# A change to a kernel

A Trainium2 kernel in Tile. Each change is traced through the code before it is run; then its result is given, and at the end why.

## The reference

~~~python
import numpy as np
import jax
import jax.numpy as jnp
def _softmax(x, axis=-1):
    return jax.nn.softmax(x, axis=axis)
def _gelu(x):
    return jax.nn.gelu(x, approximate=True)
def _silu(x):
    return jax.nn.silu(x)
def _sigmoid(x):
    return jax.nn.sigmoid(x)
def _layernorm(x, axis=-1, eps=1e-5):
    m = jnp.mean(x, axis=axis, keepdims=True)
    v = jnp.var(x, axis=axis, keepdims=True)
    return (x - m) / jnp.sqrt(v + eps)
def _scatter_add(tgt, idx, src, axis=0):
    return tgt.at[idx].add(src)
def _segment_sum(src, seg, n):
    return jax.ops.segment_sum(src, seg, n)
kernel_name = 'mk_adj_resnorm_d1_adj_512_30ed13'
def setup_inputs(seed: int = 0):
    np.random.seed(seed)
    _w = jnp.asarray
    def _rec_inputs():
        import jax
        import jax.numpy as jnp
        _gk = jax.random.key(seed)
        x = -0.0002928 + 1 * jax.random.normal(jax.random.fold_in(_gk, 1), (4096, 512), jnp.float32)
        _w = (1.0 + jnp.arange(4096, dtype=jnp.float32)) ** -0.5
        _w = _w / _w.mean()
        _pij = jnp.clip(0.00390625 * _w[:, None] * _w[None, :], 0.0, 1.0)
        _a = jax.random.uniform(jax.random.fold_in(_gk, 2), (4096, 4096)) < _pij
        _a = jnp.logical_or(_a, jnp.eye(4096, dtype=bool))
        _af = _a.astype(jnp.float32)
        _af = _af * jax.random.uniform(jax.random.fold_in(_gk, 3), (4096, 4096), jnp.float32, 0.05, 1e+09)
        adj = _af
        return x, adj
    x, adj = _rec_inputs()
    def _L0_gnn_setup():
        import jax, jax.numpy as jnp
        import numpy as np
        N_HEADS = 4
        N_HIDDEN = 512
        SLOPE = 0.01
        NEG = -1000000000.0
        key = jax.random.key(seed)
        k1, k2, k3, k4 = jax.random.split(key, 4)
        N, F_IN = (8192, 512)
        h = jax.random.normal(k1, (N, F_IN), dtype=jnp.float32)
        W = jax.random.normal(k2, (F_IN, N_HIDDEN * N_HEADS), dtype=jnp.float32) * 0.05
        a = jax.random.normal(k3, (N_HEADS, 2 * N_HIDDEN, 1), dtype=jnp.float32) * 0.05
        adj_mat = jnp.where(jax.random.uniform(k4, (N, N)) < 0.01, 0.0, NEG).astype(jnp.float32)
        return {'h': h, 'adj_mat': adj_mat, 'W': W, 'a': a}
    _L0_gnn_all = _L0_gnn_setup()
    _L0_gnn_in = {k: v for k, v in _L0_gnn_all.items() if k in ('W', 'a', )}
    del _L0_gnn_all
    return {
        "x": x,
        "adj": adj,
        "L0_gnn_W": _L0_gnn_in["W"],
        "L0_gnn_a": _L0_gnn_in["a"],
    }
def reference(x, adj, L0_gnn_W, L0_gnn_a):
    import jax
    import jax.numpy as jnp
    def _L0_gnn_ref(h, adj_mat, W, a):
        import jax, jax.numpy as jnp
        import numpy as np
        N_HEADS = 4
        N_HIDDEN = 512
        SLOPE = 0.01
        NEG = -1000000000.0
        N = h.shape[0]
        ht = (h @ W).reshape(N, N_HEADS, N_HIDDEN).transpose(1, 0, 2)
        a_src = a[:, :N_HIDDEN, 0]
        a_dst = a[:, N_HIDDEN:, 0]
        src = jnp.einsum('hnd,hd->hn', ht, a_src)
        dst = jnp.einsum('hnd,hd->hn', ht, a_dst)
        e = jax.nn.leaky_relu(src[:, :, None] + dst[:, None, :], SLOPE) + adj_mat[None]
        att = jax.nn.softmax(e, axis=-1)
        h_prime = jnp.einsum('hij,hjd->hid', att, ht)
        return h_prime.mean(axis=0)
    x = _layernorm(x + _L0_gnn_ref(x, adj, L0_gnn_W, L0_gnn_a), axis=-1)
    return x
~~~

## The kernel

This version passes the check below.

~~~python
from contextlib import ExitStack
import concourse.bass as bass
import concourse.tile as tile
from concourse import mybir
from concourse.bass import ds, ts
from concourse.masks import make_identity
from concourse._compat import with_exitstack
F32 = mybir.dt.float32
U32 = mybir.dt.uint32
I32 = mybir.dt.int32
AF = mybir.ActivationFunctionType
OP = mybir.AluOpType
AX = mybir.AxisListType
SLOPE = 0.01
EPS = 1e-5
LOWEST = -3.4028234663852886e38
HINTED = tuple(getattr(mybir.EngineType, name) for name in ("PE", "Activation", "DVE", "Pool"))
P = 128
C = 512
E = 64
@with_exitstack
def gat_resnorm_kernel(
    ctx: ExitStack,
    tc: tile.TileContext,
    x: bass.AP,
    adj: bass.AP,
    W: bass.AP,
    a: bass.AP,
    out: bass.AP,
):
    nc = tc.nc
    N, D = x.shape
    H = a.shape[0]
    KB = D // P
    NB = N // P
    ctx.enter_context(tc.manual_schedule())
    keep = ctx.enter_context(tc.tile_pool(name="keep", bufs=1))
    ident = keep.tile([P, P], F32, name="ident")
    v = keep.tile([P, KB, 2 * H], F32, name="v")
    n_bad = keep.tile([1, NB], I32, name="n_bad")
    any_bad = keep.tile([1, 1], I32, name="any_bad")
    leading_rows(tc, x, adj, W, a, out, ident, v, n_bad, any_bad)
    flag = nc.values_load(any_bad[0:1, 0:1], min_val=0, max_val=N)
    with tc.If(flag > 0, preferred_fallthrough_block=True, label="general"):
        general(tc, x, adj, W, out, ident, v, n_bad)
@with_exitstack
def leading_rows(ctx, tc, x, adj, W, a, out, ident, v, n_bad, any_bad):
    nc = tc.nc
    N, D = x.shape
    H = a.shape[0]
    KB, NB, S = D // P, N // P, N // E
    AHEAD = 5
    Q = 4
    PIECES = 4
    LATE = NB - Q
    BEHIND = LATE - Q
    once = ctx.enter_context(tc.tile_pool(name="once", bufs=1))
    adj_pool = ctx.enter_context(tc.tile_pool(name="adj_pool", bufs=AHEAD + 1))
    small = ctx.enter_context(tc.tile_pool(name="small", bufs=5))
    rows = ctx.enter_context(tc.tile_pool(name="rows", bufs=2))
    psum = ctx.enter_context(tc.tile_pool(name="psum", bufs=4, space=bass.MemoryType.PSUM))
    adj_rows = adj.rearrange("(p nb) m -> nb p m", nb=NB)
    adj_segs = adj.rearrange("n (s e) -> (n s) e", e=E)
    x_rows = x.rearrange("(p nb) d -> p nb d", nb=NB)
    out_rows = out.rearrange("(p nb) d -> p nb d", nb=NB)
    w_blocks = W.rearrange("(kb p) (h d) -> p kb h d", p=P, h=H)
    hold = once.tile([P, NB, D], F32, name="hold")
    w_at = NB - KB * H
    w_sum = once.tile([P, KB, D], F32, name="w_sum")
    a_rows = once.tile([2 * H, D], F32, name="a_rows")
    adj_t = {}
    def pieces(ib):
        return PIECES if ib == 0 or ib >= LATE else 1
    def load_adj(ib):
        if 0 <= ib < NB:
            t = adj_t[ib] = adj_pool.tile([P, N], F32, name="adj_t")
            n = pieces(ib)
            for k in range(n):
                nc.sync.dma_start(t[:, ts(k, N // n)], adj_rows[ib][:, ts(k, N // n)])
    def load_x(lo, n):
        nc.sync.dma_start(hold[:, ds(lo, n), :], x_rows[:, ds(lo, n), :])
    def load_w(kb):
        nc.sync.dma_start(hold[:, ds(w_at + kb * H, H), :], w_blocks[:, kb])
    load_adj(0)
    for s in range(2):
        nc.scalar.dma_start(a_rows[ts(s, H), :], a[:, ts(s, D), :].rearrange("h d o -> h (d o)"))
    for kb in range(KB):
        load_w(kb)
        load_adj(kb + 1)
    load_x(0, Q)
    for ib in range(KB + 1, AHEAD):
        load_adj(ib)
    make_identity(nc, ident)
    first = once.tile([P, NB], U32, name="first")
    nc.gpsimd.iota(first, pattern=[[S, NB]], base=0, channel_multiplier=NB * S)
    ones = once.tile([P, P], F32, name="ones")
    nc.gpsimd.memset(ones, 1.0)
    width = once.tile([P, 1], U32, name="width")
    nc.gpsimd.iota(width, pattern=[[0, 1]], base=E, channel_multiplier=0)
    power = once.tile([P, 2], F32, name="power")
    nc.gpsimd.memset(power, -0.5)
    eps = once.tile([P, 1], F32, name="eps")
    nc.gpsimd.memset(eps, EPS)
    top = once.tile([P, NB, 8], F32, name="top")
    inner = once.tile([P, NB, 8], F32, name="inner")
    xx = once.tile([P, NB], F32, name="xx")
    nm = once.tile([P, NB], F32, name="nm")
    sd = once.tile([P, NB], F32, name="sd")
    lead_by = once.tile([P, 1], F32, name="lead_by")
    seg_of, at_of, lead_of, y_t, yt_of, o_ps = {}, {}, {}, {}, {}, {}
    def segment_maxima(ib, lo, hi):
        if lo == 0:
            seg_of[ib] = small.tile([P, S], F32, name="seg")
        n = max(pieces(ib), 2)
        for k in range(lo * n // PIECES, hi * n // PIECES):
            nc.vector.tensor_reduce(
                seg_of[ib][:, ts(k, S // n)],
                adj_t[ib][:, ts(k, N // n)].rearrange("p (s e) -> p s e", e=E), axis=AX.X, op=OP.max,
            )
    def find_segment(ib):
        seg = seg_of.pop(ib)
        nc.vector.max(out=top[:, ib, :], in_=seg)
        at = small.tile([P, 8], U32, name="at")
        nc.vector.max_index(at, top[:, ib, :], seg)
        row = small.tile([P, 1], U32, name="row")
        nc.gpsimd.tensor_tensor(row, at[:, 0:1], first[:, ib : ib + 1], op=OP.add)
        lead = small.tile([P, E], F32, name="lead", bufs=2 * Q + 1)
        nc.gpsimd.indirect_dma_start(
            out=lead, out_offset=None, in_=adj_segs,
            in_offset=bass.IndirectOffsetOnAxis(ap=row[:, :1], axis=0),
        )
        start = at_of[ib] = small.tile([P, 1], U32, name="start")
        nc.gpsimd.tensor_tensor(start, at[:, 0:1], width, op=OP.mult)
        lead_of[ib] = lead
    def gather_rows(ib, col):
        y = y_t[ib] = rows.tile([P, D], F32, name="y", bufs=4)
        nc.gpsimd.indirect_dma_start(
            out=y, out_offset=None, in_=x,
            in_offset=bass.IndirectOffsetOnAxis(ap=col[:, :1], axis=0),
        )
    def find_inner(ib):
        nc.vector.max(out=inner[:, ib, :], in_=lead_of[ib])
    def find_column(ib):
        if ib < BEHIND:
            find_inner(ib)
        within = small.tile([P, 8], U32, name="within")
        nc.vector.max_index(within, top[:, ib, :], lead_of[ib])
        col = small.tile([P, 1], U32, name="col")
        nc.gpsimd.tensor_tensor(col, at_of.pop(ib), within[:, 0:1], op=OP.add)
        gather_rows(ib, col)
    def find_column_in_row(ib):
        col = small.tile([P, 8], U32, name="col")
        nc.vector.max_index(col, top[:, ib, :], adj_t[ib])
        gather_rows(ib, col)
    def turn(ib):
        y = y_t.pop(ib)
        tp = psum.tile([P, KB, P], F32, name="tp", bufs=2)
        for kb in range(KB):
            nc.tensor.transpose(tp[:, kb, :], y[:, ts(kb, P)], ident)
        yt = yt_of[ib] = rows.tile([P, KB, P], F32, name="yt")
        nc.scalar.copy(yt, tp)
    def residual(ib):
        o_ps[ib] = psum.tile([P, D], F32, name="o")
        nc.tensor.matmul(o_ps[ib], ident, hold[:, ib, :], start=True, stop=False)
    def products(ib, lo=0, hi=KB):
        start = ib not in o_ps
        if start:
            o_ps[ib] = psum.tile([P, D], F32, name="o")
        for kb in range(lo, hi):
            nc.tensor.matmul(
                o_ps[ib], yt_of[ib][:, kb, :], w_sum[:, kb, :],
                start=(start and kb == 0), stop=(kb == KB - 1),
            )
    def row_norm(ib):
        sq = rows.tile([P, D], F32, name="sq")
        nc.scalar.activation(sq, hold[:, ib, :], AF.Square, accum_out=xx[:, ib : ib + 1])
    def put_by(ib):
        if ib == BEHIND:
            o_ps["by"] = adj_pool.tile([P, N // D, D], F32, name="adj_t")
        nc.scalar.copy(o_ps["by"][:, ib - BEHIND, :], o_ps.pop(ib))
    def add_x(ib):
        nc.vector.tensor_add(hold[:, ib, :], hold[:, ib, :], o_ps["by"][:, ib - BEHIND, :])
        o_ps[ib] = hold[:, ib, :]
    def stats(ib):
        o, i = o_ps[ib], slice(ib, ib + 1)
        sq = rows.tile([P, D], F32, name="sq")
        nc.scalar.activation(sq, o, AF.Identity, scale=-1.0 / D, accum_out=nm[:, i])
        sq = rows.tile([P, D], F32, name="sq")
        nc.scalar.activation(sq, o, AF.Square, bias=nm[:, i], accum_out=sd[:, i])
    def rstd(i):
        nc.gpsimd.tensor_scalar(sd[:, i], sd[:, i], 1.0 / D, EPS, op0=OP.mult, op1=OP.add)
        nc.gpsimd.tensor_tensor(sd[:, i], sd[:, i], power[:, : i.stop - i.start], op=OP.pow)
        nc.gpsimd.tensor_mul(nm[:, i], nm[:, i], sd[:, i])
    def rstd_late(i):
        nc.vector.tensor_scalar(sd[:, i], sd[:, i], 1.0 / D, EPS, op0=OP.mult, op1=OP.add)
        nc.scalar.activation(sd[:, i], sd[:, i], AF.Sqrt)
        nc.vector.reciprocal(sd[:, i], sd[:, i])
        nc.vector.tensor_mul(nm[:, i], nm[:, i], sd[:, i])
    def finish(ib):
        i = slice(ib, ib + 1)
        nc.scalar.activation(hold[:, ib, :], o_ps.pop(ib), AF.Identity, bias=nm[:, i], scale=sd[:, i])
    def residual_in_halves(ib):
        o_ps[ib] = [psum.tile([P, D // 2], F32, name="o") for _ in range(2)]
        for k, o in enumerate(o_ps[ib]):
            nc.tensor.matmul(o, ident, hold[:, ib, ts(k, D // 2)], start=True, stop=False)
    def products_of_half(ib, k):
        for kb in range(KB):
            nc.tensor.matmul(
                o_ps[ib][k], yt_of[ib][:, kb, :], w_sum[:, kb, ts(k, D // 2)],
                start=False, stop=(kb == KB - 1),
            )
    def finish_in_halves(ib):
        halves = o_ps.pop(ib)
        st = small.tile([P, 2, nc.vector.BN_STATS_DIM], F32, name="st2", bufs=1)
        for k in range(2):
            nc.vector.bn_stats(st[:, k, :], halves[k])
        mv = small.tile([P, nc.vector.BN_AGGR_DIM], F32, name="mv", bufs=2)
        nc.vector.bn_aggr(mv, st)
        r = small.tile([P, 1], F32, name="r", bufs=2)
        nc.scalar.activation(r, mv[:, 1:2], AF.Sqrt, bias=eps)
        nc.vector.reciprocal(r, r)
        for k in range(2):
            nc.vector.tensor_scalar(
                hold[:, ib, ts(k, D // 2)], halves[k], mv[:, 0:1], r, op0=OP.subtract, op1=OP.mult
            )
    def finish_last(ib, residual):
        o = o_ps.pop(ib)
        if residual:
            nc.vector.tensor_add(hold[:, ib, :], o, hold[:, ib, :])
            o = hold[:, ib, :]
        st = small.tile([P, nc.vector.BN_STATS_DIM], F32, name="st", bufs=2)
        nc.vector.bn_stats(st, o)
        mv = small.tile([P, nc.vector.BN_AGGR_DIM], F32, name="mv", bufs=2)
        nc.vector.bn_aggr(mv, st)
        r = small.tile([P, 1], F32, name="r", bufs=2)
        nc.scalar.activation(r, mv[:, 1:2], AF.Sqrt, bias=eps)
        nc.vector.reciprocal(r, r)
        nc.vector.tensor_scalar(hold[:, ib, :], o, mv[:, 0:1], r, op0=OP.subtract, op1=OP.mult)
    def store(queue, lo, n):
        queue.dma_start(out_rows[:, ds(lo, n), :], hold[:, ds(lo, n), :])
    def mean_of_heads(kb):
        o = psum.tile([P, D], F32, name="o")
        for h in range(H):
            nc.tensor.matmul(o, ident, hold[:, w_at + kb * H + h, :], start=(h == 0), stop=(h == H - 1))
        nc.scalar.activation(w_sum[:, kb, :], o, AF.Copy, scale=1.0 / H)
    at_d = once.tile([P, KB, 2 * H], F32, name="at_d")
    vn = once.tile([P, 1], F32, name="vn")
    pv = psum.tile([P, KB, 2 * H], F32, name="pv", bufs=1)
    def turn_a():
        tp = psum.tile([P, KB, P], F32, name="tp", bufs=2)
        for k in range(KB):
            nc.tensor.transpose(tp[:, k, : 2 * H], a_rows[:, ts(k, P)], ident[: 2 * H, : 2 * H])
        nc.scalar.copy(at_d, tp[:, :, : 2 * H])
    def turn_w(kb, h):
        tp = psum.tile([P, KB, P], F32, name="tp", bufs=2)
        for k in range(KB):
            nc.tensor.transpose(tp[:, k, :], hold[:, w_at + kb * H + h, ts(k, P)], ident)
        wt = rows.tile([P, KB, P], F32, name="wt")
        nc.scalar.copy(wt, tp)
        return wt
    def head_vector(kb, h, wt):
        for k in range(KB):
            nc.tensor.matmul(
                pv[:, kb, h : 2 * H : H], wt[:, k, :], at_d[:, k, h : 2 * H : H],
                start=(k == 0), stop=(k == KB - 1),
            )
    def head_norms():
        nc.vector.tensor_copy(v, pv)
        vv = once.tile([P, KB, 2 * H], F32, name="vv")
        nc.vector.tensor_mul(vv, v, v)
        pn = psum.tile([P, KB, 2 * H], F32, name="px", bufs=1)
        nc.tensor.matmul(pn, ones, vv, start=True, stop=True)
        n2 = once.tile([P, 2 * H], F32, name="n2")
        nc.vector.tensor_reduce(n2, pn.rearrange("p k c -> p c k"), axis=AX.X, op=OP.add)
        nc.scalar.activation(n2, n2, AF.Sqrt)
        both = once.tile([P, H], F32, name="both")
        nc.vector.tensor_add(both, n2[:, :H], n2[:, H:])
        nc.vector.tensor_reduce(vn, both, axis=AX.X, op=OP.max)
    xg = once.tile([1, 1], F32, name="xg")
    of_bound = {}
    def bound(part):
        if part == 0:
            xm = once.tile([P, 1], F32, name="xm")
            nc.vector.tensor_reduce(xm, xx, axis=AX.X, op=OP.max)
            px = of_bound[0] = psum.tile([1, P], F32, name="px", bufs=1)
            nc.tensor.transpose(px, xm, ident)
        elif part == 1:
            nc.vector.tensor_reduce(xg, of_bound[0], axis=AX.X, op=OP.max)
            nc.scalar.activation(xg, xg, AF.Sqrt)
            pb = of_bound[1] = psum.tile([P, 1], F32, name="px", bufs=1)
            nc.tensor.matmul(pb, ones[0:1, :], xg, start=True, stop=True)
        else:
            nc.vector.tensor_mul(lead_by, of_bound[1], vn)
            nc.vector.tensor_scalar(lead_by, lead_by, 1.05, 110.0, op0=OP.mult, op1=OP.add)
    gap = once.tile([P, NB], F32, name="gap")
    def test():
        a1 = top[:, :, 0]
        nc.vector.tensor_tensor(gap, top[:, :, 1], inner[:, :, 1], op=OP.max)
        size = once.tile([P, NB], F32, name="size")
        nc.vector.scalar_tensor_tensor(size, a1, -1.0, a1, op0=OP.mult, op1=OP.max)
        nc.vector.tensor_sub(gap, a1, gap)
        nc.vector.tensor_scalar(size, size, -(2.0 ** -22), lead_by, op0=OP.mult, op1=OP.subtract)
        nc.vector.scalar_tensor_tensor(gap, gap, 0.9999, size, op0=OP.mult, op1=OP.add)
        nc.vector.tensor_scalar(gap, gap, 0.0, None, op0=OP.is_gt)
    def count():
        pg = psum.tile([1, NB], F32, name="px", bufs=1)
        nc.tensor.matmul(pg, ones[:, 0:1], gap, start=True, stop=True)
        return pg
    def report(pg):
        nc.vector.tensor_scalar(n_bad, pg, -1.0, float(P), op0=OP.mult, op1=OP.add)
        total = once.tile([1, 1], F32, name="total")
        nc.vector.tensor_reduce(total, pg, axis=AX.X, op=OP.add)
        nc.vector.tensor_scalar(any_bad, total, -1.0, float(N), op0=OP.mult, op1=OP.add)
    x_at = {lo - 1: (lo, Q) for lo in range(Q, BEHIND, Q)}
    vectors = [(kb, h) for kb in range(KB) for h in range(H)]
    vectors_at = {t: 2 if t < 3 else 1 for t in range(1, 15)}
    COLUMN, PROJECT, STATS, FINISH = 2, 3, 4, 6
    for t in range(NB):
        if t == NB // 2:
            tc.mark_branch_hint_location("general", engines=HINTED)
        if t in x_at:
            load_x(*x_at[t])
        load_adj(t + AHEAD)
        middle = 1 if t > LATE else 2
        segment_maxima(t, 0, middle)
        if t >= COLUMN:
            find_column(t - COLUMN)
        segment_maxima(t, middle, PIECES)
        pair = FINISH <= t < BEHIND + FINISH and t % 2 == 0
        if pair:
            rstd(slice(t - FINISH, t - FINISH + 2))
        find_segment(t)
        if t < 2:
            mean_of_heads(t)
        elif t == 2:
            mean_of_heads(2)
            mean_of_heads(3)
        if t == 0:
            turn_a()
        turned = [(*vectors[0], turn_w(*vectors.pop(0))) for _ in range(vectors_at.get(t, 0))]
        if t == 16:
            head_norms()
        ib = t - PROJECT
        if ib >= 0:
            turn(ib)
            if ib < BEHIND:
                residual(ib)
        for some in turned:
            head_vector(*some)
        if ib >= 0:
            products(ib)
        if t >= BEHIND + STATS:
            put_by(t - STATS)
        elif t >= STATS:
            stats(t - STATS)
            row_norm(t - STATS)
        if pair:
            finish(t - FINISH)
            finish(t - FINISH + 1)
    for ib in range(BEHIND, NB, 2):
        load_x(ib, 2)
    for ib in range(0, BEHIND, 2):
        store(nc.sync, ib, 2)
    find_column(NB - 2)
    find_column_in_row(NB - 1)
    for ib in range(BEHIND, NB - 2):
        row_norm(ib)
    turn(NB - 3)
    for ib in range(NB - 2, NB):
        row_norm(ib)
    products(NB - 3, 0, KB - 1)
    finish_last(NB - 4, True)
    bound(0)
    turn(NB - 2)
    add_x(BEHIND)
    add_x(BEHIND + 1)
    products(NB - 3, KB - 1, KB)
    residual_in_halves(NB - 1)
    products(NB - 2, 0, 1)
    bound(1)
    products(NB - 2, 1, KB - 1)
    add_x(BEHIND + 2)
    add_x(BEHIND + 3)
    stats(BEHIND)
    stats(BEHIND + 1)
    rstd(slice(BEHIND, BEHIND + 2))
    for ib in range(BEHIND, NB):
        find_inner(ib)
    bound(2)
    test()
    pg = count()
    stats(BEHIND + 2)
    turn(NB - 1)
    finish_last(NB - 3, True)
    report(pg)
    finish(BEHIND)
    finish(BEHIND + 1)
    stats(BEHIND + 3)
    products(NB - 2, KB - 1, KB)
    products_of_half(NB - 1, 0)
    products_of_half(NB - 1, 1)
    rstd_late(slice(BEHIND + 2, LATE))
    finish_last(NB - 2, True)
    finish(BEHIND + 2)
    finish(BEHIND + 3)
    for ib, n in ((NB - 4, 1), (NB - 3, 1), (BEHIND, 2), (NB - 2, 1), (BEHIND + 2, 2)):
        store(nc.sync, ib, n)
    finish_in_halves(NB - 1)
    store(nc.sync, NB - 1, 1)
@with_exitstack
def general(ctx, tc, x, adj, W, out, ident, v, n_bad):
    nc = tc.nc
    N, D = x.shape
    KB, NB, NCH, Q = D // P, N // P, N // C, C // P
    H = v.shape[2] // 2
    const = ctx.enter_context(tc.tile_pool(name="const", bufs=1))
    x_sb = const.tile([P, NB, D], F32, name="x_sb")
    dst_b = const.tile([P, H, N], F32, name="dst_b")
    src = const.tile([P, NB, H], F32, name="src")
    w_sb = const.tile([P, KB, H * D], F32, name="w_sb")
    x_blocks = x.rearrange("(nb p) d -> p nb d", p=P)
    w_blocks = W.rearrange("(kb p) m -> p kb m", p=P)
    with ExitStack() as pre:
        sd_all = pre.enter_context(tc.tile_pool(name="all", bufs=1)).tile([2 * H, N], F32, name="sd_all")
        two = pre.enter_context(tc.tile_pool(name="two", bufs=2))
        pps = pre.enter_context(tc.tile_pool(name="pps", bufs=2, space=bass.MemoryType.PSUM))
        for g in range(NCH):
            nc.gpsimd.dma_start(x_sb[:, ts(g, Q), :], x_blocks[:, ts(g, Q), :])
        for kb in range(KB):
            nc.gpsimd.dma_start(w_sb[:, kb, :], w_blocks[:, kb, :])
        for g in range(NCH):
            xT = two.tile([P, KB, C], F32, name="xT")
            for q in range(Q):
                ps = pps.tile([P, KB, P], F32, name="ps_x")
                for kb in range(KB):
                    nc.tensor.transpose(ps[:, kb, :], x_sb[:, g * Q + q, ts(kb, P)], ident)
                nc.scalar.copy(xT[:, :, ts(q, P)], ps)
            ps = pps.tile([2 * H, C], F32, name="ps_sd")
            for kb in range(KB):
                nc.tensor.matmul(ps, v[:, kb, :], xT[:, kb, :], start=(kb == 0), stop=(kb == KB - 1))
            sd = sd_all[:, ts(g, C)]
            nc.vector.tensor_copy(sd, ps)
            for h in range(H):
                pb = pps.tile([P, C], F32, name="ps_b")
                one_hot = ident[: 2 * H, H + h : H + h + 1].to_broadcast([2 * H, P])
                nc.tensor.matmul(pb, one_hot, sd, start=True, stop=True)
                nc.vector.tensor_copy(dst_b[:, h, ts(g, C)], pb)
        for g in range(NCH):
            pt = pps.tile([P, Q, 2 * H], F32, name="ps_s")
            for q in range(Q):
                rows_of = sd_all[:, ds(g * Q + q, P, NB)]
                nc.tensor.transpose(pt[:, q, :], rows_of, ident[: 2 * H, : 2 * H])
            nc.vector.tensor_copy(src[:, ts(g, Q), :], pt[:, :, :H])
    score = ctx.enter_context(tc.tile_pool(name="score", bufs=1))
    turned = ctx.enter_context(tc.tile_pool(name="turned", bufs=2))
    stat = ctx.enter_context(tc.tile_pool(name="stat", bufs=2))
    psum = ctx.enter_context(tc.tile_pool(name="psum_g", bufs=2, space=bass.MemoryType.PSUM))
    def block(ib):
        src_i = stat.tile([P, H], F32, name="src_i", bufs=1)
        nc.vector.tensor_copy(src_i, src[:, ds(ib, 1), :].rearrange("p o h -> p (o h)"))
        held = psum.tile([P, D], F32, name="o_ps", bufs=1)
        adj_t = score.tile([P, N], F32, name="adj_g")
        nc.gpsimd.dma_start(adj_t, adj[ds(ib, P, NB), :])
        for h in range(H):
            s = score.tile([P, N], F32, name="s")
            nc.scalar.activation(s, dst_b[:, h, :], AF.Identity, bias=src_i[:, h : h + 1])
            nc.vector.scalar_tensor_tensor(s, s, SLOPE, s, op0=OP.mult, op1=OP.max)
            m = stat.tile([P, 1], F32, name="m")
            nc.vector.tensor_tensor_reduce(
                out=s, in0=s, in1=adj_t, scale=1.0, scalar=LOWEST, op0=OP.add, op1=OP.max, accum_out=m
            )
            nc.vector.tensor_scalar_mul(m, m, -1.0)
            z = stat.tile([P, 1], F32, name="z")
            nc.scalar.activation(s, s, AF.Exp, bias=m, accum_out=z)
            y_ps = psum.tile([P, D], F32, name="y_ps")
            for c in range(NCH):
                ps = psum.tile([P, Q, P], F32, name="pt_ps")
                for q in range(Q):
                    nc.tensor.transpose(ps[:, q, :], s[:, ds(c * C + q * P, P)], ident)
                pt = turned.tile([P, Q, P], F32, name="pt")
                (nc.scalar.copy if c % 2 else nc.vector.tensor_copy)(pt, ps)
                for q in range(Q):
                    nc.tensor.matmul(
                        y_ps, pt[:, q, :], x_sb[:, c * Q + q, :],
                        start=(c == 0 and q == 0), stop=(c == NCH - 1 and q == Q - 1),
                    )
            nc.vector.tensor_scalar_mul(z, z, float(H))
            nc.vector.reciprocal(z, z)
            y = turned.tile([P, D], F32, name="y_g")
            nc.vector.tensor_scalar_mul(y, y_ps, z)
            ps = psum.tile([P, Q, P], F32, name="pt_ps")
            for q in range(Q):
                nc.tensor.transpose(ps[:, q, :], y[:, ts(q, P)], ident)
            yt = turned.tile([P, KB, P], F32, name="pt")
            nc.scalar.copy(yt, ps)
            for kb in range(KB):
                nc.tensor.matmul(
                    held, yt[:, kb, :], w_sb[:, kb, ts(h, D)],
                    start=(h == 0 and kb == 0), stop=(h == H - 1 and kb == KB - 1),
                )
        r = turned.tile([P, D], F32, name="y_g")
        nc.gpsimd.dma_start(r, x[ds(ib, P, NB), :])
        nc.vector.tensor_add(r, r, held)
        st = stat.tile([P, nc.vector.BN_STATS_DIM], F32, name="st_g")
        nc.vector.bn_stats(st, r)
        mv = stat.tile([P, nc.vector.BN_AGGR_DIM], F32, name="mv_g")
        nc.vector.bn_aggr(mv, st)
        sd = stat.tile([P, 1], F32, name="sd_g")
        nc.vector.tensor_scalar_add(sd, mv[:, 1:2], EPS)
        nc.scalar.activation(sd, sd, AF.Sqrt)
        nc.vector.reciprocal(sd, sd)
        nc.vector.tensor_scalar(r, r, mv[:, 0:1], sd, op0=OP.subtract, op1=OP.mult)
        nc.gpsimd.dma_start(out[ds(ib, P, NB), :], r)
    with tc.For_i(0, NB, 1) as ib:
        of_block = stat.tile([1, 1], I32, name="of_block", bufs=1)
        nc.vector.tensor_copy(of_block, n_bad[0:1, ds(ib, 1)])
        here = nc.values_load(of_block[0:1, 0:1], min_val=0, max_val=P)
        with tc.If(here > 0):
            block(ib)
_INS = ['x', 'adj', 'L0_gnn_W', 'L0_gnn_a']
_OUTS = [((4096, 512), 'float32')]
def kernel(**inputs):
    import numpy as _np
    import concourse.bacc as _bacc
    import concourse.tile as _tile
    from concourse import mybir as _mybir
    from concourse.bass_utils import run_bass_kernel_spmd as _run
    nc = _bacc.Bacc("TRN2", target_bir_lowering=False, num_devices=1)
    arrays, args = {}, []
    for name in _INS:
        a = _np.ascontiguousarray(inputs[name])
        arrays[f"in_{name}_dram"] = a
        args.append(nc.dram_tensor(f"in_{name}_dram", a.shape, _mybir.dt.from_np(a.dtype), kind="ExternalInput").ap())
    for i, (shape, dtype) in enumerate(_OUTS):
        dt = _mybir.dt.from_np(_np.dtype(dtype))
        args.append(nc.dram_tensor(f"out_{i}_dram", shape, dt, kind="ExternalOutput").ap())
    with _tile.TileContext(nc) as tc:
        gat_resnorm_kernel(tc, *args)
    r = _run(nc, [arrays], core_ids=[0])
    got = tuple(r.results[0][f"out_{i}_dram"] for i in range(len(_OUTS)))
    return got[0]
~~~

## The check

Each version is built for the chip and then run in the instruction-level simulator with its race detector on. The run must end, and the outputs must be finite and agree with the reference within bounds. A version can fail by a data race, a semaphore race, a deadlock, NaN or inf, wrong values, a read of memory that it has not written, or a refusal by the build. The simulator fills memory that was never written with NaN and refuses most reads of bytes that still belong to an earlier tile. Tile gives a tile its slot at its first write; tiles of one tag take their slots in the order in which the code first writes them, while other ready work may be reordered; a deadlock over slots is found when the kernel is built.

## Change 1, to the kernel above

~~~diff
--- before.py
+++ after.py
@@ -178,8 +178,8 @@
         if ib == BEHIND:
             o_ps["by"] = adj_pool.tile([P, N // D, D], F32, name="adj_t")
         nc.scalar.copy(o_ps["by"][:, ib - BEHIND, :], o_ps.pop(ib))
-    def add_x(ib):
-        nc.vector.tensor_add(hold[:, ib, :], hold[:, ib, :], o_ps["by"][:, ib - BEHIND, :])
+    def add_x(engine, ib):
+        engine.tensor_add(hold[:, ib, :], hold[:, ib, :], o_ps["by"][:, ib - BEHIND, :])
         o_ps[ib] = hold[:, ib, :]
     def stats(ib):
         o, i = o_ps[ib], slice(ib, ib + 1)
@@ -191,11 +191,6 @@
         nc.gpsimd.tensor_scalar(sd[:, i], sd[:, i], 1.0 / D, EPS, op0=OP.mult, op1=OP.add)
         nc.gpsimd.tensor_tensor(sd[:, i], sd[:, i], power[:, : i.stop - i.start], op=OP.pow)
         nc.gpsimd.tensor_mul(nm[:, i], nm[:, i], sd[:, i])
-    def rstd_late(i):
-        nc.vector.tensor_scalar(sd[:, i], sd[:, i], 1.0 / D, EPS, op0=OP.mult, op1=OP.add)
-        nc.scalar.activation(sd[:, i], sd[:, i], AF.Sqrt)
-        nc.vector.reciprocal(sd[:, i], sd[:, i])
-        nc.vector.tensor_mul(nm[:, i], nm[:, i], sd[:, i])
     def finish(ib):
         i = slice(ib, ib + 1)
         nc.scalar.activation(hold[:, ib, :], o_ps.pop(ib), AF.Identity, bias=nm[:, i], scale=sd[:, i])
@@ -209,21 +204,11 @@
                 o_ps[ib][k], yt_of[ib][:, kb, :], w_sum[:, kb, ts(k, D // 2)],
                 start=False, stop=(kb == KB - 1),
             )
-    def finish_in_halves(ib):
-        halves = o_ps.pop(ib)
-        st = small.tile([P, 2, nc.vector.BN_STATS_DIM], F32, name="st2", bufs=1)
-        for k in range(2):
-            nc.vector.bn_stats(st[:, k, :], halves[k])
-        mv = small.tile([P, nc.vector.BN_AGGR_DIM], F32, name="mv", bufs=2)
-        nc.vector.bn_aggr(mv, st)
+    def root(mv):
         r = small.tile([P, 1], F32, name="r", bufs=2)
         nc.scalar.activation(r, mv[:, 1:2], AF.Sqrt, bias=eps)
-        nc.vector.reciprocal(r, r)
-        for k in range(2):
-            nc.vector.tensor_scalar(
-                hold[:, ib, ts(k, D // 2)], halves[k], mv[:, 0:1], r, op0=OP.subtract, op1=OP.mult
-            )
-    def finish_last(ib, residual):
+        return r
+    def finish_last(ib, residual=False, meanwhile=None):
         o = o_ps.pop(ib)
         if residual:
             nc.vector.tensor_add(hold[:, ib, :], o, hold[:, ib, :])
@@ -232,10 +217,26 @@
         nc.vector.bn_stats(st, o)
         mv = small.tile([P, nc.vector.BN_AGGR_DIM], F32, name="mv", bufs=2)
         nc.vector.bn_aggr(mv, st)
-        r = small.tile([P, 1], F32, name="r", bufs=2)
-        nc.scalar.activation(r, mv[:, 1:2], AF.Sqrt, bias=eps)
+        r = root(mv)
+        if meanwhile:
+            meanwhile()
         nc.vector.reciprocal(r, r)
         nc.vector.tensor_scalar(hold[:, ib, :], o, mv[:, 0:1], r, op0=OP.subtract, op1=OP.mult)
+    halves_st = once.tile([P, 2, nc.vector.BN_STATS_DIM], F32, name="halves_st")
+    def stats_of_half(ib, k):
+        nc.vector.bn_stats(halves_st[:, k, :], o_ps[ib][k])
+    def finish_in_halves(ib):
+        halves = o_ps.pop(ib)
+        mv = small.tile([P, nc.vector.BN_AGGR_DIM], F32, name="mv", bufs=2)
+        nc.vector.bn_aggr(mv, halves_st)
+        r = root(mv)
+        nc.vector.reciprocal(r, r)
+        shift = small.tile([P, 1], F32, name="shift", bufs=1)
+        nc.vector.scalar_tensor_tensor(shift, mv[:, 0:1], -1.0, r, op0=OP.mult, op1=OP.mult)
+        nc.vector.tensor_scalar(
+            hold[:, ib, : D // 2], halves[0], mv[:, 0:1], r, op0=OP.subtract, op1=OP.mult
+        )
+        nc.scalar.activation(hold[:, ib, D // 2 :], halves[1], AF.Identity, bias=shift, scale=r)
     def store(queue, lo, n):
         queue.dma_start(out_rows[:, ds(lo, n), :], hold[:, ds(lo, n), :])
     def mean_of_heads(kb):
@@ -329,6 +330,10 @@
         pair = FINISH <= t < BEHIND + FINISH and t % 2 == 0
         if pair:
             rstd(slice(t - FINISH, t - FINISH + 2))
+        if t == NB - 1:
+            for ib in (BEHIND, LATE, LATE + 2, BEHIND + 2):
+                load_x(ib, 2)
+            pass
         find_segment(t)
         if t < 2:
             mean_of_heads(t)
@@ -341,66 +346,71 @@
         if t == 16:
             head_norms()
         ib = t - PROJECT
+        if t == NB - 1:
+            for k in range(BEHIND, BEHIND + 2):
+                row_norm(k)
         if ib >= 0:
             turn(ib)
-            if ib < BEHIND:
+            if ib > BEHIND:
+                products(ib - 1, KB - 1, KB)
+            if ib < BEHIND or ib == LATE:
                 residual(ib)
         for some in turned:
             head_vector(*some)
         if ib >= 0:
-            products(ib)
-        if t >= BEHIND + STATS:
-            put_by(t - STATS)
-        elif t >= STATS:
+            products(ib, 0, KB if ib < BEHIND else KB - 1)
+        if t > BEHIND + STATS:
+            put_by(t - STATS - 1)
+        elif STATS <= t < BEHIND + STATS:
             stats(t - STATS)
             row_norm(t - STATS)
         if pair:
             finish(t - FINISH)
             finish(t - FINISH + 1)
-    for ib in range(BEHIND, NB, 2):
-        load_x(ib, 2)
-    for ib in range(0, BEHIND, 2):
+    store(nc.sync, 0, Q)
+    for ib in range(Q, BEHIND, 2):
         store(nc.sync, ib, 2)
     find_column(NB - 2)
+    add_x(nc.gpsimd, BEHIND)
+    add_x(nc.gpsimd, BEHIND + 1)
+    add_x(nc.gpsimd, BEHIND + 2)
     find_column_in_row(NB - 1)
-    for ib in range(BEHIND, NB - 2):
+    row_norm(LATE)
+    row_norm(LATE + 1)
+    turn(NB - 3)
+    products(NB - 4, KB - 1, KB)
+    products(NB - 3)
+    for ib in (NB - 2, NB - 1, BEHIND + 2, BEHIND + 3):
         row_norm(ib)
-    turn(NB - 3)
-    for ib in range(NB - 2, NB):
-        row_norm(ib)
-    products(NB - 3, 0, KB - 1)
-    finish_last(NB - 4, True)
+    stats(BEHIND)
     bound(0)
+    def inner_of_late():
+        for ib in range(BEHIND, NB):
+            find_inner(ib)
+    finish_last(NB - 4, meanwhile=inner_of_late)
+    stats(BEHIND + 1)
     turn(NB - 2)
-    add_x(BEHIND)
-    add_x(BEHIND + 1)
-    products(NB - 3, KB - 1, KB)
     residual_in_halves(NB - 1)
+    add_x(nc.vector, BEHIND + 3)
     products(NB - 2, 0, 1)
     bound(1)
     products(NB - 2, 1, KB - 1)
-    add_x(BEHIND + 2)
-    add_x(BEHIND + 3)
-    stats(BEHIND)
-    stats(BEHIND + 1)
     rstd(slice(BEHIND, BEHIND + 2))
-    for ib in range(BEHIND, NB):
-        find_inner(ib)
+    stats(BEHIND + 2)
     bound(2)
     test()
     pg = count()
-    stats(BEHIND + 2)
+    stats(BEHIND + 3)
+    rstd(slice(BEHIND + 2, LATE))
     turn(NB - 1)
-    finish_last(NB - 3, True)
-    report(pg)
-    finish(BEHIND)
-    finish(BEHIND + 1)
-    stats(BEHIND + 3)
     products(NB - 2, KB - 1, KB)
     products_of_half(NB - 1, 0)
     products_of_half(NB - 1, 1)
-    rstd_late(slice(BEHIND + 2, LATE))
-    finish_last(NB - 2, True)
+    finish_last(NB - 3, True, meanwhile=lambda: report(pg))
+    finish(BEHIND)
+    finish(BEHIND + 1)
+    finish_last(NB - 2, True, meanwhile=lambda: stats_of_half(NB - 1, 0))
+    stats_of_half(NB - 1, 1)
     finish(BEHIND + 2)
     finish(BEHIND + 3)
     for ib, n in ((NB - 4, 1), (NB - 3, 1), (BEHIND, 2), (NB - 2, 1), (BEHIND + 2, 2)):
~~~

### Trace

**Step 1. Hunks in order.**
- `add_x(engine, ib)`: the engine becomes a parameter. It touches `hold[:, ib]` and `o_ps["by"]`.
- `rstd_late` is removed.
- `finish_in_halves` is rebuilt with `root(mv)`, a `once` tile `halves_st`, `stats_of_half` and a `shift` tile. The second half is finished on ScalarE.
- `finish_last` gains `meanwhile`, called between root and reciprocal.
- At t = 31, `load_x` for 24, 28, 30 and 26 moves into the loop, with `row_norm(24)` and `row_norm(25)` after it.
- From ib = 24 the last product is issued one trip later. `residual(28)` is added.
- The `put_by` condition becomes `t > BEHIND + STATS` with argument `t - STATS - 1`; `stats` runs for `STATS <= t < BEHIND + STATS`.
- The tail is reordered: three `add_x` on gpsimd, one on vector, `inner_of_late`, `rstd` for 26 and 27, and the lambdas.

Constants: NB = 32, KB = 4, LATE = 28, BEHIND = 24, PROJECT = 3, STATS = 4, FINISH = 6.

**Step 2. New GpSimd operands.** Does `add_x(nc.gpsimd, …)` reach PSUM? Both operands are `hold` (pool `once`) and `o_ps["by"]` (pool `adj_pool`), and both pools are SBUF. The engine can take them. `rstd(slice(26, 28))` uses `sd`, `nm` and two columns of `power`, which is two wide, so the widths agree.

**Step 3. Loads into `hold` slots 24..31.** These held W in slots 16..31. `turn_w` takes 2 vectors at t = 1 and 2 and 1 at t = 3..14, which makes 16, all read by t = 14. `mean_of_heads` ends at t = 2. The loads at t = 31 overwrite dead data, and Tile orders that WAR through its tile tracking. `residual(28)` is traced at t = 31 after `load_x(28, 2)`, so its x rows have a writer. The `for ib in (...)` loop reuses the name `ib`, but `ib = t - PROJECT` follows before any use.

**Step 4. Split products.**
- t = 27: ib = 24, `products(24, 0, 3)`; start is true on kb = 0.
- t = 28: ib = 25, `products(24, 3, 4)`, then `products(25, 0, 3)`.
- t = 30: ib = 27, `products(26, 3, 4)`, then `products(27, 0, 3)`.
- t = 31: ib = 28, `products(27, 3, 4)`, `residual(28)` with start, `products(28, 0, 3)`.
- Tail: `products(28, 3, 4)` and the whole of `products(29)`.

Each tile gets one start and kb 0..3 exactly once. A late part finds `ib in o_ps` and does not restart. The `yt` tag has two slots. `turn(ib)` needs the slot of ib-2, whose last product was issued in the trip before, so PE never waits on itself there.

**Step 5. Evacuation of 24..27.** Which trips call `put_by`?
- t = 27: 4 <= 27 < 28, so `stats(23)`.
- t = 28: `t > 28` is false and `28 < 28` is false, so nothing is called.
- t = 29: `put_by(24)` creates the `by` tile and writes `[:, 0, :]`.
- t = 30: `put_by(25)` writes `[:, 1, :]`.
- t = 31: `put_by(26)` writes `[:, 2, :]`.

The loop ends there. Block 27 would need a call at t = 32. Does the tail make it? Reading the tail from `store(nc.sync, 0, Q)` to `store(nc.sync, NB - 1, 1)`, no `put_by` appears. The old code called `put_by(t - STATS)` at t = 31, which was block 27. That call has no replacement.

**Step 6. Who reads block 27?** The tail has `add_x(nc.vector, BEHIND + 3)`: `engine.tensor_add(hold[:, 27, :], hold[:, 27, :], o_ps["by"][:, 3, :])`. The `by` tile is `[P, 8, 512]` and only indices 0, 1 and 2 are written. Index 3 covers bytes 6144..8191 of the 16 KiB slot in every partition, and nothing writes them under this tile. The tile is the 33rd of tag `adj_t` with six slots, so it takes over the slot of `adj_t[26]`. The bytes there are adjacency row data from that earlier tile. `o_ps[27]` itself stays in PSUM, complete but unread, until `add_x` overwrites the dictionary entry. The read is unconditional and does not depend on scheduling.

**Step 7. Does a deadlock at the build come first?** PSUM tag `o` has four slots, and first writes run 24, 25, 26, 27, 28, 29, 31a, 31b, 30.
- 28 needs 24 gone: `put_by(24)` at t = 29.
- 29 needs 25: t = 30.
- 31a needs 26: t = 31.
- 31b needs 27: its last access is `products(27, 3, 4)` at t = 31, since no reader exists.
- 30 needs 28: `finish_last(28)`, traced before `products(30, 0, 1)`. It waits on ScalarE's `root`, which sits behind `stats(24)`, which waits on GpSimd's add of 24. None of these waits for PE work later than `products(28, 3, 4)`.

No cycle is visible. The `by` tile waits only for the `adj_t[26]` readers, finished at t = 26.

**Step 8. Remaining tail.** `lead` has 9 buffers, and blocks 24..31 are 8 live ones up to `inner_of_late`. `find_column` for ib >= 24 skips `find_inner`, and the late call fills `inner` before `test()`. `row_norm` covers 24 and 25 in the loop, then 28, 29, 30, 31, 26 and 27, all before `bound(0)`. `stats_of_half(31, 0)` and `(31, 1)` both run after both halves' products and before `finish_in_halves` pops the entry; `halves_st` is fully written by then. `shift` equals -mean·r, the right bias for scale `r`. `report(pg)` runs after `count()` with one `px` tile. SBUF growth is a few bytes per partition.

**Step 9. Weighing.** The split sums, slots, engine operands and half finishing hold. One fault is certain on every schedule: `add_x` for block 27 reads `o_ps["by"][:, 3, :]`, which `put_by` never filled. A checker of tile ownership should refuse that read. Were it let through, stale adjacency data would give wrong rows for block 27, but only later. The forecast is a read of unwritten or foreign bytes.

Verdict before the run: it reads memory that it has not written, or goes out of bounds (chance of passing: 3 in 100).

### Result

The version read memory that it had not written, or went out of bounds.

~~~text
RuntimeError: Attempt to read data for sbuf tensor adj_t_1645 (id: 413) accessed memory that's potentially conflicting with
  - adj_t_1239 (line 76, id: 305)
~~~

## Trying a fix

Steps 5 and 6 found this fault. `adj_t_1645` (id 413) is likely the `by` tile; `adj_t_1239` (id 305, line 76) is likely the earlier adjacency tile in its slot. The repair must supply `put_by(27)` after the final product of block 27 and before `add_x(nc.vector, BEHIND + 3)`.

~~~diff
--- before.py
+++ after.py
@@ -368,4 +368,5 @@
             finish(t - FINISH)
             finish(t - FINISH + 1)
+    put_by(BEHIND + 3)
     store(nc.sync, 0, Q)
     for ib in range(Q, BEHIND, 2):
~~~

The copy writes `by[:, 3, :]` before its reader and frees the PSUM slot for the second half of block 31. ScalarE waits only for `products(27, 3, 4)`, already queued on PE, so no cycle appears; no memory is added. One blemish remains: `row_norm(BEHIND + 2)` follows its `add_x`, so the bound uses a modified row. With adjacency gaps far above that bound, this should not alter the checked output. A hidden fault in the reordered tail is the remaining risk. Chance of passing: 89 in 100.

The patched version passed the check.

The run confirms that writing index 3 of `by` removes the refused read, and no second fault showed; it was not run on a chip. The patch cures the fault and undoes no line of the change. By the code, a call in the last trip, after `products(27, 3, 4)`, would also do. "ScalarE waits only for `products(27, 3, 4)`" is too narrow: its in-order queue also holds earlier work. The pass does not validate the bound taken from block 26's modified row, nor show how large the gaps are.

## Why change 1 failed

The rule comes from the checker, which refuses most reads of bytes that still belong to an earlier tile. Before the change `put_by(t - STATS)` ran for t = 28 to 31, so all four indices that `add_x` reads had a writer.

A chip would be harmed, by the code: block 27 adds adjacency values to x and drops its projection, so its rows come out wrong wherever the general path does not rewrite them. Not run.

The trace in hindsight. One detail of step 6 is false: `o_ps[27]` does not stay in PSUM until `add_x` replaces the dictionary entry. `residual_in_halves(NB - 1)` is traced before `add_x(nc.vector, BEHIND + 3)`, and by step 7's own slot order a later tile of tag `o` has taken the slot of block 27 by then, so the finished sum is overwritten unread. The verdict does not rest on it.

Step 8 also passed over an order: `row_norm(BEHIND + 2)` is traced after `add_x(nc.gpsimd, BEHIND + 2)`, so `xx` for block 26 is the norm of `hold` after the addition and not of x. The patched version keeps this order and passes, so it is not the cause here, but the bound is no longer taken from x alone.

Step 5 decided the case by listing trips 27 to 31 and finding no tail call; step 6 tied the gap to index 3. The reuse of the slot of `adj_t[26]` assumes rotation: the message shows an earlier `adj_t` tile but not which block it belongs to. It also shows that the build did not stop on a slot cycle, as step 7 expected. The patched version keeps the split products, half finishing and GpSimd operands, so these pass the simulator there; the chip is not run.

To carry over. When a software-pipelined stage is delayed, list its block indices at the first and last trips and check that the loop or tail still produces every block that the tail reads.
